# A change to a kernel

A Trainium2 kernel in raw Bass. Each change is traced through the code before it is run; then its result is given, and at the end why.

## The inputs

From the reference program:

~~~python
kernel_name = 'mk_xattn_seq_d4_seqx_r8_4ece1c'
~~~

The reference program's inputs, by name, type and shape:

~~~text
x: float32 [4, 256, 160]
ctx_768: float32 [4, 512, 96]
L0_xattn_Wq: float32 [160, 160]
L0_xattn_Wk: float32 [96, 160]
L0_xattn_Wv: float32 [96, 160]
L0_xattn_Wo: float32 [160, 160]
L0_xattn_bo: float32 [160]
L1_xattn_n1_g: float32 [160]
L1_xattn_n1_b: float32 [160]
L1_xattn_q1: float32 [160, 160]
L1_xattn_k1: float32 [160, 160]
L1_xattn_v1: float32 [160, 160]
L1_xattn_o1_w: float32 [160, 160]
L1_xattn_o1_b: float32 [160]
L1_xattn_n2_g: float32 [160]
L1_xattn_n2_b: float32 [160]
L1_xattn_q2: float32 [160, 160]
L1_xattn_k2: float32 [96, 160]
L1_xattn_v2: float32 [96, 160]
L1_xattn_o2_w: float32 [160, 160]
L1_xattn_o2_b: float32 [160]
L1_xattn_n3_g: float32 [160]
L1_xattn_n3_b: float32 [160]
L1_xattn_ff_w1: float32 [160, 1280]
L1_xattn_ff_b1: float32 [1280]
L1_xattn_ff_w2: float32 [640, 160]
L1_xattn_ff_b2: float32 [160]
L2_xattn_Wq: float32 [160, 160]
L2_xattn_Wk: float32 [96, 160]
L2_xattn_Wv: float32 [96, 160]
L2_xattn_Wq_ca: float32 [4, 160]
L2_xattn_Wk_ca: float32 [96, 160]
L2_xattn_Wv_ca: float32 [96, 160]
L2_xattn_Wout: float32 [160, 160]
L2_xattn_b_out: float32 [160]
L3_xattn_n1_g: float32 [160]
L3_xattn_n1_b: float32 [160]
L3_xattn_q1: float32 [160, 160]
L3_xattn_k1: float32 [160, 160]
L3_xattn_v1: float32 [160, 160]
L3_xattn_o1_w: float32 [160, 160]
L3_xattn_o1_b: float32 [160]
L3_xattn_n2_g: float32 [160]
L3_xattn_n2_b: float32 [160]
L3_xattn_q2: float32 [160, 160]
L3_xattn_k2: float32 [96, 160]
L3_xattn_v2: float32 [96, 160]
L3_xattn_o2_w: float32 [160, 160]
L3_xattn_o2_b: float32 [160]
L3_xattn_n3_g: float32 [160]
L3_xattn_n3_b: float32 [160]
L3_xattn_ff_w1: float32 [160, 1280]
L3_xattn_ff_b1: float32 [1280]
L3_xattn_ff_w2: float32 [640, 160]
L3_xattn_ff_b2: float32 [160]
~~~

## The kernel

This version passes the check below. Parts that the changes do not touch are left out, as marked.

~~~python
from contextlib import ExitStack
import numpy as np
import concourse.bass as bass
from concourse import mybir
F32 = mybir.dt.float32
FR = mybir.dt.float32r
ALU = mybir.AluOpType
ACT = mybir.ActivationFunctionType
AX = mybir.AxisListType
B, SQ, D = 4, 256, 160
SK, C = 512, 96
P = 128
TQ = SQ // P
DH = D // 2
FF = 4 * D
FC = FF // P
NCA = 4
NENC = SK - NCA
EPS = 1e-5
ATT = {
    0: dict(kind="cross", H=20, dh=8, sr=32, nq=SQ, nk=SK, hps=2, hpm=1),
    1: dict(kind="self", H=20, dh=8, sr=32, nq=SQ, nk=SQ, hps=2, hpm=2),
    2: dict(kind="cross", H=20, dh=8, sr=32, nq=SQ, nk=SK, hps=2, hpm=1),
    3: dict(kind="enc", H=8, dh=20, sr=64, nq=SQ, nk=NENC, hps=2, hpm=1),
    4: dict(kind="ca", H=8, dh=20, sr=64, nq=C, nk=SQ, hps=2, hpm=2),
    5: dict(kind="self", H=20, dh=8, sr=32, nq=SQ, nk=SQ, hps=2, hpm=2),
    6: dict(kind="cross", H=20, dh=8, sr=32, nq=SQ, nk=SK, hps=2, hpm=1),
}
PHASES = [(0,), (1,), (2,), (4, 3), (5,), (6,)]
WARM_UP = 4
LAST_WARM = 4
LAST_FEED = ("ff3", B - 1)
N_CONST = 8
N_BANK = 7
N_P = 8
RING = 4
RUN = 1
PV_LAG = 2
FIRST_W = 3
K_LEAD = 4
TAIL = 40
BG_LEAD = 11
M_LEAD = 8
W_MAIN = {"q0": (0, 160), "o0": (160, 320), "q3": (320, 480), "o3": (480, 640)}
W_BLOCK = {"qkv": (0, 480), "o1": (480, 640), "q2": (640, 800), "o2": (800, 960)}
W_CTX = {0: (0, 320), 3: (320, 640), "ca": (640, 960)}
BIAS = {0: 0, 1: 1, 2: 2, "ff1": 3, 3: 4, 5: 5, 6: 6, "ff3": 7}
LNS = {1: 0, 2: 1, "ff1": 2, 5: 3, 6: 4, "ff3": 5}
PHASE = {u: ph for ph, us in enumerate(PHASES) for u in us}
def instance(u, b):
    return B * PHASE[u] + b
def chunk_rows(nk, c):
    return min(P, nk - P * c)
def of(u):
    return P // ATT[u]["sr"]
def half(u, h):
    return h % of(u) // (of(u) // 2)
def same_half(u, qd):
    hs = range(4 * qd, 4 * qd + 4)
    return [[h for h in hs if half(u, h) == k] for k in range(2)]
def runs(u):
    n_c = -(-ATT[u]["nk"] // P)
    return [list(range(c, min(c + RUN, n_c))) for c in range(0, n_c, RUN)]
def items_of(u, qd):
    a, tiles = ATT[u], q_tiles(u)
    per = [[(t, rows, hs[i:i + a["hpm"]]) for i in range(0, 2, a["hpm"]) for t, rows in tiles] for hs in same_half(u, qd)]
    return [item for both in zip(per[1], per[0]) for item in both]
def q_tiles(u):
    return [(t, P) for t in range(TQ)] if ATT[u]["nq"] == SQ else [(TQ, ATT[u]["nq"])]
def merge(one, other):
    out, j = [], 0
    for i, s in enumerate(one):
        out.append(s)
        while j < (i + 1) * len(other) // len(one):
            out.append(other[j])
            j += 1
    return out + other[j:]
def ctx_keys(u, b):
    s = []
    for pair in range(2):
        s += [("kv_proj", u, b, t) for t in (2 * pair, 2 * pair + 1)]
        s += [("k_tr", u, b, pair, gg) for gg in range(3 if ATT[u]["sr"] == 32 else 2)]
    return s
def queries(u, b):
    return [("q_proj", u, b)] + [("q_tr", u, b, gg) for gg in range(3 if ATT[u]["sr"] == 32 else 2)]
def normed(tag, b):
    return [("ln", tag, b), ("norm", tag, b), ("h_tr", tag, b)]
def before(ph, b):
    if ph == 0:
        return [[("ctx_tr", b)] + ctx_keys(0, b), [("h_tr", 0, b)] + queries(0, b)]
    if ph in (1, 4):
        u = PHASES[ph][0]
        return [normed(u, b) + [("qkv_proj", u, b, t) for t in range(TQ)] + [("k_tr", u, b, 0, gg) for gg in range(3)]
                + [("q_tr", u, b, gg) for gg in range(3)]]
    if ph == 3:
        return [[("ca_q", b), ("q_tr", 4, b, 0)] + ctx_keys(3, b) + [("ca_kv", b), ("x_keys", b), ("k_tr", 4, b, 0, 0), ("k_tr", 4, b, 0, 1)],
                [("h_tr", 3, b)] + queries(3, b)]
    u = PHASES[ph][0]
    return [normed(u, b) + queries(u, b), ctx_keys(u, b)]
def behind(ph, b):
    def output(u):
        return [("x_bias", u, b)] + [("o_nat", u, b, i) for i in range(3)] + [("o_tr", u, b), ("o_proj", u, b)]
    def feed(tag):
        first = [("ln", tag, b), ("x_bias", tag, b), ("norm", tag, b), ("f_tr", tag, b)]
        if (tag, b) == LAST_FEED:
            return first + [(kind, tag, b, i) for i in range(3) for kind in ("ff_g", "ff_a")] + [("ff_o", tag, b)]
        return (first + [("ff_g", tag, b, i) for i in range(3)] + [("gelu", tag, b)]
                + [("ff_a", tag, b, i) for i in range(3)] + [("ff_o", tag, b)])
    if ph == 3:
        return [("x_bias", 3, b), ("o_nat", 3, b, 0), ("o_tr", 3, b), ("c_o", b), ("o_proj", 3, b)]
    steps = output(PHASES[ph][0])
    return steps + feed("ff1") if ph == 2 else steps + feed("ff3") + [("store", b)] if ph == 5 else steps
def last_rows(b):
    return [("o_nat", 4, b, 0), ("c_tr", b), ("c_q", b), ("c_s", b), ("c_norm", b), ("c_p", b)]
def rounded_weights(k):
    return [(kind, k, part) for part in range(2) for kind in ("w_in", "w_high", "w_low")]
def plan():
    quads, slots, span = [], [], []
    for ph, us in enumerate(PHASES):
        for b in range(B):
            first = len(slots)
            for u in us:
                a = ATT[u]
                n_c = -(-a["nk"] // P)
                for qd in range(a["H"] // 4):
                    n, start = len(quads), len(slots)
                    for c in range(n_c):
                        for k, heads in enumerate(same_half(u, qd)):
                            slots.append(dict(n=n, u=u, b=b, c=c, heads=heads, last=c == n_c - 1 and k == 1))
                    quads.append(dict(n=n, b=b, u=u, qd=qd, start=start, n_c=n_c, first=start == first, slots=list(range(start, len(slots))),
                                      items=items_of(u, qd)))
            span.append((first, len(slots)))
    due = {}
    def put(s, rank, step):
        due[step] = (s, rank, len(due))
    for q in quads:
        n, s0 = q["n"], q["start"]
        w = FIRST_W if q["first"] else len(quads[n - 1]["slots"])
        hi = s0 - M_LEAD
        lo = hi - w
        m = len(q["items"])
        if ATT[q["u"]]["sr"] == 32:
            put(lo - K_LEAD, 0, ("kdma", n))
        for i in range(m):
            put(lo + (i * w) // m, 1, ("max", n, i))
        put(hi, 2, ("negm", n))
        put(hi, 3, ("mtr", n))
        for i, cs in enumerate(runs(q["u"])):
            last = max(s for s in q["slots"] if slots[s]["c"] == cs[-1])
            put(last + PV_LAG, 2, ("pv", n, i))
        put(q["slots"][-1] + PV_LAG, 3, ("oev", n))
    total = len(slots)
    lead = M_LEAD + FIRST_W + K_LEAD + 1
    stages = [[], [], [], []]
    def spread(lo, hi, steps):
        for i, step in enumerate(steps):
            put(lo + i * max(hi - lo, 1) / len(steps), 4, step)
    stages[2].append(([("ctx_tr", b) for b in range(B)], [rounded_weights(0)]))
    spread(span[0][1], span[3][1], rounded_weights(0))
    for k in range(len(PHASES) * B):
        ph, b = divmod(k, B)
        lists = before(ph, b)
        spread(span[k - 1][0] - lead if k else -80, span[k][0] - lead, spread_lists(lists))
        first = [("k_tr", 0, 0, 1, 2), ("q_tr", 0, 0, 2)] if k == 1 else []
        stages[k % 2].append((first, lists))
        last = {u: [q["n"] for q in quads if q["b"] == b and q["u"] == u][-1] for u in PHASES[ph]}
        until = span[k + 1][1] if k + 1 < len(span) else total + TAIL
        if ph == 3:
            spread(quads[last[4]]["slots"][-1] + PV_LAG + 1, span[k][1], last_rows(b))
            stages[2].append(([("oev", last[4])], [last_rows(b)]))
        spread(span[k][1] + PV_LAG + 1 - BG_LEAD, until, behind(ph, b))
        stages[3 if k == len(PHASES) * B - 1 else 2].append(([("oev", last[PHASES[ph][-1]])], [behind(ph, b)]))
        if (ph, b) == (3, B - 1):
            stages[2].append(([], [rounded_weights(1)]))
            spread(span[k][1], span[k + 2][1], rounded_weights(1))
    for s in range(total):
        put(s, -1, ("st", s))
    order, place = simulate(quads, slots, due, stages)
    return order, place, quads, slots
def takes_buffer(step):
    kind = step[0]
    if kind in ("kv_proj", "qkv_proj", "k_tr", "x_keys"):
        u, b = (4, step[1]) if kind == "x_keys" else step[1:3]
        last = kind == "k_tr" and step[4] == (1 if ATT[u]["sr"] == 64 else 2)
        return "ks", (u, b, step[3] // 2 if kind == "kv_proj" else step[3] if kind == "k_tr" else 0), last
    if kind in ("w_in", "w_high", "w_low"):
        return "gate", step[1:], kind == "w_low"
    if kind in ("ff_g", "gelu", "ff_a", "ff_o"):
        return None if step[1:3] == LAST_FEED else ("gate", step[2], kind == "ff_o")
    if kind == "ca_q" or kind == "q_tr" and step[1] == 4:
        return "qs_ca", step[1] if kind == "ca_q" else step[2], kind == "q_tr"
    if kind in ("q_proj", "q_tr") and step[1] == 3:
        return "qs_enc", step[2], kind == "q_tr" and step[3] == 1
    if kind in ("c_tr", "c_q", "c_s", "c_norm", "c_p", "c_o") or kind == "o_nat" and step[1] == 4:
        return "c", step[2 if kind == "o_nat" else 1], kind == "c_o"
    return None
def ring_places(quads):
    own = [q["n"] for q in quads if ATT[q["u"]]["sr"] == 32]
    return {n: (i % RING, i // RING, own[i - RING] if i >= RING else None) for i, n in enumerate(own)}
def spread_lists(lists):
    return merge(*lists) if len(lists) == 2 else lists[0]
def cost(step, quads):
    kind = step[0]
    act = lambda *ns: [("act", sum(60 + 0.834 * n for n in ns))]
    dve = lambda *ns: [("dve", sum(60 + 1.05 * n for n in ns))]
    f32 = lambda n: 1.67 * n
    if kind in ("kdma", "max", "negm", "mtr", "pv", "oev", "st"):
        q = [q for q in quads if step[1] in q["slots"]][0] if kind == "st" else quads[step[1]]
        u = q["u"]
        a = ATT[u]
        nq, nk, groups = a["nq"], a["nk"], 4 * a["sr"] // P
    elif kind in ("kv_proj", "k_tr", "q_tr", "q_proj", "qkv_proj", "o_nat") and len(step) > 2:
        a = ATT[step[1]]
        n_g = a["H"] * a["sr"] // P
    if kind == "kdma":
        return 0, [("dma", 2600)]
    if kind == "low":
        return 0, dve(*{"kv_proj": [160], "qkv_proj": [160, 160], "q_proj": [320], "ca_q": [160], "f_tr": [256, 256]}[step[1][0]])
    if kind == "max":
        rows = a["hpm"] * nk
# ... lines 221 to 227 left out
    if kind == "pv":
        return len(runs(u)[step[2]]) * nq * 1.57, []
    if kind == "oev":
        return 0, act(nq)
    if kind in ("k_tr", "q_tr"):
        if step[1] == 4 and kind == "q_tr":
            return 4 * TR, act(4 * C)
        n = min(2, n_g - 2 * step[-1])
        return 2 * n * TR, act(n * SQ)
    if kind == "o_nat":
        n = len(parts_of(step[1], step[3]))
        return n * TR, dve(4 * n, 32 * n, LINK)
    if kind in ("ff_g", "ff_a"):
        n = min(2, FC - 2 * step[3])
        return n * 4 * 107, (act if kind == "ff_g" else dve)(*n * [SQ])
    return {
        "ctx_tr": (4 * TR, act(32, 512)), "kv_proj": (f32(320), act(320, 160)),
        "q_proj": (f32(640), act(640)), "qkv_proj": (f32(960), act(320, 320, 160)),
        "h_tr": (4 * TR, act(256, 256)), "f_tr": (4 * TR, act(512)), "o_tr": (4 * TR, act(256, 256)),
        "o_proj": (f32(640), dve(320)), "ln": (0, [("dve", 760), ("pool", 910)]), "norm": (0, dve(200, 200) if step[1] not in ("ff1", "ff3") else dve(160, 160, 160, 160, 128)),
        "w_in": (0, [("dma", 3000)]), "w_high": (0, act(FC * SQ)), "w_low": (0, dve(FC * SQ)),
        "x_bias": (0, [("pool", 821)]), "x_keys": (0, act(640, 320) + dve(320)),
        "gelu": (0, [("act", 3700)]), "ff_o": (f32(10 * D), dve(320)), "ca_q": (f32(160), act(320)),
        "ca_kv": (350, dve(32, 32, 160)), "c_tr": (2 * TR, act(96, 96)), "c_q": (f32(4 * 96), act(96, 96)),
        "c_s": (f32(64), dve(32, 32) + act(32)), "c_norm": (0, dve(32, 8, 32)), "c_p": (f32(256), act(256)), "c_o": (f32(512), dve(256, 256)),
        "store": (0, []),
    }[kind]
LINK = 60
TR = 109
HANDOFF = 210
MODE = 95
ENTER = {"rows": 195, "full": 195, "columns": 92}
STALL = 60
DMA_LATENCY = 2000
HORIZON = 12000
PATIENCE = 800
OTHERS = 0.1
def read_out(q):
    if q["qd"] or q["b"] < 2 and PHASE[q["u"]] == 0:
        return []
    ph, b = divmod(instance(q["u"], q["b"]) - 2, B)
    if q["u"] == 4:
        return [("o_nat", 4, b, 0)] if ph == 3 else []
    u = PHASES[ph][-1]
    return [("o_nat", u, b, 0 if u == 3 else 2)]
def simulate(quads, slots, due, stages):
    streams = [[("st", s) for s in range(len(slots))], [], [], []]
    places = ring_places(quads)
    for q in quads:
        n = q["n"]
        streams[1] += [("kdma", n)] * (n in places) + [("max", n, i) for i in range(len(q["items"]))] + [("negm", n)]
        streams[2].append(("mtr", n))
        streams[3] += [("pv", n, i) for i in range(len(runs(q["u"])))] + [("oev", n)]
    last_of, last_quad = {}, {}
    for q in quads:
        last_quad[instance(q["u"], q["b"])] = q
    for step in due:
        if step[0] in ("k_tr", "q_tr"):
            last_of[step[:3]] = step
    pv_of = {}
    for q in quads:
        for i, cs in enumerate(runs(q["u"])):
            for s in q["slots"]:
                if slots[s]["c"] in cs:
                    pv_of[s] = ("pv", q["n"], i)
    def free(step, k):
        if k < 0:
            return []
        q = last_quad[k]
        if step[0] == "k_tr" and ATT[q["u"]]["sr"] == 32:
            return [("max", q["n"], len(q["items"]) - 1)]
        return [("oev", q["n"])]
    def needs(step):
        if step[0] == "q_tr" and step[1] == 4:
            return data_needs(step) + ([("oev", max(q["n"] for q in quads if q["u"] == 4 and q["b"] == step[2] - 2))] if step[2] >= 2 else [])
        return data_needs(step) + (free(step, instance(4 if step[0] == "x_keys" else step[1], step[1 if step[0] == "x_keys" else 2])
                                        - (2 if step[0] == "k_tr" else 3))
                                   if step[0] in ("kv_proj", "qkv_proj", "x_keys", "k_tr", "q_tr") else [])
    def data_needs(step):
        kind = step[0]
        if kind == "kdma":
            q = quads[step[1]]
            before = places[q["n"]][2]
            return [last_of["k_tr", q["u"], q["b"]]] + ([("st", quads[before]["slots"][-1])] if before is not None else [])
        if kind == "max":
            q = quads[step[1]]
            return [last_of["q_tr", q["u"], q["b"]], ("kdma", q["n"]) if q["n"] in places else last_of["k_tr", q["u"], q["b"]]]
        if kind == "negm":
            return [("max", step[1], len(quads[step[1]]["items"]) - 1)] + ([("mtr", step[1] - 1)] if step[1] else [])
# ... lines 317 to 321 left out
        if kind == "pv":
            cs = runs(quads[step[1]]["u"])[step[2]]
            return ([("st", max(s for s in quads[step[1]]["slots"] if slots[s]["c"] == cs[-1]))]
                    + ([("oev", step[1] - 1)] if step[1] and step[2] == 0 else []))
        if kind == "oev":
            return [("pv", step[1], len(runs(quads[step[1]]["u"])) - 1)] + read_out(quads[step[1]])
        if kind == "kv_proj":
            return [("ctx_tr", step[2])]
        if kind == "k_tr":
            u, b, pr = step[1:4]
            return [("x_keys", b)] if u == 4 else [("low", ("qkv_proj", u, b, 1))] if ATT[u]["kind"] == "self" else [("low", ("kv_proj", u, b, 2 * pr + 1))]
        if kind == "q_tr":
            u, b = step[1:3]
            return [("low", ("ca_q", b) if u == 4 else ("qkv_proj", u, b, 1) if ATT[u]["kind"] == "self" else ("q_proj", u, b))]
        if kind in ("q_proj", "qkv_proj"):
            return [("h_tr", step[1], step[2])]
        if kind == "o_tr":
            return [("o_nat", step[1], step[2], i) for i in range(1 if step[1] == 3 else 3)]
        if kind == "o_proj":
            return [("c_o", step[2]) if step[1] == 3 else ("o_tr", *step[1:]), ("x_bias", *step[1:])]
        if kind == "h_tr":
            tag, b = step[1:]
            return [("norm", tag, b)] if tag in LNS else [("ff_o", "ff1", b)] if tag == 3 else []
        if kind in ("ln", "x_bias"):
            return [(*ROWS_FROM[step[1]], step[2])] if step[1] else []
        if kind == "norm":
            return [("ln", *step[1:])]
        if kind == "low":
            return [step[1]]
        if kind == "f_tr":
            return [("norm", *step[1:])] + ([("ff_o", "ff3", B - 2)] if step[1:] == LAST_FEED else [])
        if kind in ("ff_g", "ff_a"):
            return [("low", ("f_tr", *step[1:3])), ("w_low", 0 if step[1] == "ff1" else 1, 1)]
        if kind == "gelu":
            return [("ff_g", *step[1:], i) for i in range(3)]
        if kind == "ff_o":
            return [("ff_a", *step[1:], i) for i in range(3)]
        if kind == "x_keys":
            return [("ff_o", "ff1", step[1])]
        if kind == "ca_kv":
            return [("ctx_tr", step[1])] + ([("c_o", step[1] - 2)] if step[1] >= 2 else [])
        chain = {"c_tr": ("o_nat", 4, step[1], 0), "c_q": ("c_tr", step[1]), "c_s": ("c_q", step[1]),
                 "c_norm": ("c_s", step[1]),
                 "c_p": ("c_norm", step[1]), "c_o": ("c_p", step[1]), "store": ("ff_o", "ff3", step[1])}
        return [chain[kind]] if kind in chain else []
    info = {}
    def facts(step):
        if step not in info:
            pe, after = cost(step, quads)
            side = None
            if step[0] == "st":
                side = half(slots[step[1]]["u"], slots[step[1]]["heads"][0])
            if step[0] == "max":
                side = half(quads[step[1]]["u"], quads[step[1]]["items"][step[2]][2][0])
            shape = "rows" if step[0] in ("st", "max") else "columns" if step[0] == "pv" else "full"
            info[step] = (needs(step), pe, after, shape, side, takes_buffer(step), due.get(step, (-10**6, 0, 0)), banks_of(step))
        return info[step]
    class State:
        def __init__(self, other=None):
            self.past = other.past if other else {}
            self.done = dict(other.done) if other else {}
            self.heads = list(other.heads) if other else [0] * len(streams)
            self.stage = list(other.stage) if other else [0] * len(stages)
            self.chains = [[list(c) for c in a] for a in other.chains] if other else [[] for _ in stages]
            self.low = list(other.low) if other else []
            self.held = dict(other.held) if other else {}
            self.clock = dict(other.clock) if other else dict(pe=0, act=0, dve=0, pool=0, dma=0)
# ... lines 389 to 392 left out
        def at(self, step):
            return self.done[step] if step in self.done else self.past.get(step)
        def firsts(self):
            for p, queue in enumerate(stages):
                if (all(c[1] == len(c[0]) for c in self.chains[p]) and self.stage[p] < len(queue)
                        and all(self.at(x) is not None for x in queue[self.stage[p]][0])):
# ... lines 399 to 403 left out
            for p, chains in enumerate(self.chains):
                for j, (c, at) in enumerate(chains):
                    if at < len(c):
                        yield c[at], ("chain", p, j)
            for step in self.low:
                yield step, ("low", step)
        def choices(self):
            out = []
            for step, home in list(self.firsts()):
                need, pe, _, shape, side, lock, rank, banks = facts(step)
                times = [self.at(x) for x in need]
                if None in times or lock and self.held.get(lock[0]) not in (None, lock[1]):
                    continue
                start = max(times, default=0)
# ... lines 418 to 426 left out
                        continue
                    ready = [x for x in open_at if x[0] <= max(start, seen)]
                    t, bank = max(ready) if ready else min(open_at)
                    start = max(start, t)
                key = (max(start, seen), rank) if pe else (max(start, self.clock["pe"]), (-10**6, 0, 0))
                out.append((key, start, free, home, step, bank))
            return out
        def take(self, choice):
            _, start, free, home, step, bank = choice
            _, pe, after, shape, side, lock, _, _ = facts(step)
            if home[0] == "stream":
                self.heads[home[1]] += 1
            elif home[0] == "chain":
                self.chains[home[1]][home[2]][1] += 1
            else:
                self.low.remove(step)
            if lock:
                self.held[lock[0]] = None if lock[2] else lock[1]
            t = start
            if pe:
                begin = max(start + (STALL if start > free - 100 and shape != "columns" else 0), free)
                self.mode, t = shape, begin + pe
                if shape == "rows":
                    self.lanes[side], self.clock["pe"] = t, begin + (pe / 2 if step[0] == "st" else 0)
                else:
                    self.lanes, self.clock["pe"] = [t, t], t
                self.work += pe / 2 if shape == "rows" else pe
            for eng, ns in after:
                t = self.clock[eng] = max(t + HANDOFF, self.clock[eng]) + ns
                self.work += OTHERS * ns
            self.done[step] = t + (DMA_LATENCY if step[0] in ("kdma", "w_in") else HANDOFF)
            if step[0] in LOW:
                self.low.append(("low", step))
            if bank is not None:
                self.banks[bank] = ("low", step) if step[0] in LOW else step
        def worth(self, choice):
            ahead = State(self)
            begin = max(self.lanes)
            ahead.take(choice)
            while max(ahead.lanes) < begin + HORIZON:
                left = ahead.choices()
                if not left:
                    break
                ahead.take(min(left, key=lambda c: c[0]))
            return (ahead.work - self.work) / (max(ahead.lanes) - begin)
    state, order, place = State(), [], {}
    while True:
        left = state.choices()
        if not left:
            return order, place
        best = min(left, key=lambda c: c[0])
        if facts(best[4])[1]:
            first = {}
            for c in sorted(left, key=lambda c: c[0]):
                if facts(c[4])[1] and c[0][0] <= best[0][0] + PATIENCE:
                    first.setdefault(facts(c[4])[3], c)
            if len(first) > 1:
                best = max(first.values(), key=state.worth)
        state.take(best)
        state.past.update(state.done)
        state.done = {}
        order.append(best[4])
        if best[5] is not None:
            place[best[4]] = best[5]
SPARE = {"ctx_tr", "kv_proj", "k_tr", "q_proj", "q_tr", "qkv_proj", "o_nat", "o_tr", "o_proj", "h_tr", "ff_g", "ff_a",
         "ff_o", "f_tr", "ca_q", "ca_kv", "c_tr", "c_q", "c_s", "c_p", "c_o", "mtr"}
BANKED = SPARE | {"st", "max"}
def banks_of(step):
    return range(N_BANK) if step[0] in BANKED else ()
LOW = {"kv_proj", "qkv_proj", "q_proj", "ca_q", "f_tr"}
SIGNALS = {
    "negm_ready": {"negm"},
    "out_full": {"pv_last"}, "out_taken": {"oev"}, "k_high": {"kv_proj", "x_keys", "qkv_proj"}, "x_split": {"x_keys"},
    "q_high": {"q_proj", "ca_q"}, "f_high": {"f_tr"}, "up_high": {"w_high"}, "up_ready": {"w_low"}, "x_biased": {"x_bias"}, "var_ready": {"ln"},
    "rstd_ready": {"ln"}, "xn_ready": {"norm"}, "gate_ready": {"gelu"}, "c_exp": {"c_s"}, "c_probs": {"c_norm"},
}
ROWS_FROM = {1: ("o_proj", 0), 2: ("o_proj", 1), "ff1": ("o_proj", 2), 3: ("ff_o", "ff1"), 5: ("o_proj", 3),
             6: ("o_proj", 5), "ff3": ("o_proj", 6)}
def parts_of(u, i):
    if u == 4:
        return [(qd, 0, C) for qd in range(2)]
    if u == 3:
        return [(qd, t, P) for t in range(TQ) for qd in range(2)]
    return [(qd, i, P) for qd in range(4)] if i < 2 else [(4, t, P) for t in range(TQ)]
def build(nc, io):
    order, place, quads, slots = plan()
    value, seen, turn, uses = {}, {}, {}, N_BANK * [0]
    for step in order:
# ... lines 515 to 517 left out
        for name, by in SIGNALS.items():
            if kinds & by:
                seen[name] = seen.get(name, 0) + 1
                value[name, step] = seen[name]
        if step[0] in BANKED:
            turn[step] = (place[step], uses[place[step]])
            uses[place[step]] += 1
    with ExitStack() as ctx:
        def sb(name, shape, dt=F32):
            return ctx.enter_context(nc.sbuf_tensor(name, shape, dt))
        def sem(name):
            return ctx.enter_context(nc.semaphore(name))
        pv_ps = ctx.enter_context(nc.psum_tensor("pv_ps", [P, 512], F32))
        bank_ps = [ctx.enter_context(nc.psum_tensor(f"bank_ps{i}", [P, 512], F32)) for i in range(N_BANK)]
# ... lines 532 to 543 left out
        identr = sb("identr", [P, P], FR)
        spread = sb("spread", [C, SQ])
        kmask = sb("kmask", [DH, 2, 32])
        vmask = sb("vmask", [32, D])
        halfpow = sb("halfpow", [P, TQ])
        def two(name, shape, dt=F32):
            return B // 2 * [sb(f"{name}{i}", shape, dt) for i in range(2)]
        def three(name, shape, dt=F32):
            return [sb(f"{name}{i}", shape, dt) for i in range(3)]
# ... lines 553 to 597 left out
        S = {name: sem(name) for name in SIGNALS}
# ... lines 599 to 603 left out
        s_ident, s_wc = sem("ident_in"), sem("context_weights_in")
        s_ca = [sem(f"last_rows_in{b}") for b in range(B)]
        s_blk = [sem(f"block_weights{i}") for i in range(2)]
        s_used = sem("probs_used")
# ... lines 608 to 619 left out
        def side(u, h):
            k = half(u, h)
            return slice(64 * k, 64 * k + 64)
        def key_op(n, h):
            u, b = quads[n]["u"], quads[n]["b"]
            g = h // of(u)
            if n in places:
                return ring[side(u, h), places[n][0], h % 2, :]
            if u == 4:
                return (kca[b][:, g, :] if g < 2 else kdense[b][:, 4, (g - 2) * SQ:(g - 1) * SQ])[side(u, h), :]
            return kdense[b][side(u, h), g, :]
        def query_rows(u, b, h):
            return query_op(u, b)[side(u, h), h // of(u), :]
        used_after, count = {}, 0
        for step in order:
            if step[0] == "pv":
                for s in quads[step[1]]["slots"]:
                    if slots[s]["c"] in runs(quads[step[1]]["u"])[step[2]]:
                        if slots[s]["last"]:
                            used_after[s] = (S["out_full"], step[1] + 1)
                        else:
                            count += 1
                            used_after[s] = (s_used, count)
        def query_op(u, b):
            return qTc[b] if ATT[u]["kind"] == "ca" else qT[instance(u, b) % 3]
        def new_sums(step):
            if step[0] not in ("kv_proj", "qkv_proj") or step[3]:
                return None
            k = instance(step[1], step[2])
            if k < 3 or ATT[step[1]]["dh"] == ATT[PHASES[(k - 3) // B][0]]["dh"]:
                return None
            return k
        sums_set = {}
        for step in order:
            if new_sums(step) is not None:
                sums_set[new_sums(step)] = len(sums_set) + 1
        def values(u, b):
            return (v20 if ATT[u]["dh"] == 8 else v8)[instance(u, b) % 3]
        def ends(tag, b):
            return b == B - 1 and tag in (6, "ff3")
        def hidden(tag, b):
            return hT_in[b]
        def natural(tag, b):
            return out_natural(tag, b) if tag in ("ff1", "ff3") else nat_in[b][:, :, :]
        def out_hidden(tag, b):
            return hT_in[B - 1] if ends(tag, b) else hT_out
        def out_natural(tag, b):
            return nat_end if ends(tag, b) else nat_out[:, :, :]
        def biased(tag, b):
            return nat_in[B - 2] if ends(tag, b) else xb
        def gate_of(tag, b):
            return gate_end if ends(tag, b) else gate
        def moments(tag, b):
            i = 2 if tag in ("ff1", "ff3") and not ends(tag, b) else b % 2
            return stats[i], mv[i], rstd[i]
        def taken(eng, step):
            b, k = turn[step]
            eng.wait_ge(bank_taken[b], k + 1)
        def query_stack(u, b):
            return qs20[b] if ATT[u]["sr"] == 32 else qs8
        def block_in(eng, u, b):
            eng.wait_ge(s_blk[0 if u in (1, 2) else 1], 64)
        def wts(name, lo=0, hi=None):
            a, b = W_BLOCK[name]
            return slice(a + lo, a + hi if hi is not None else b)
        def context_in(sp, b):
            sp.dma_start(ctx_n[b], io["ctx"][b].rearrange("(t r) c -> r t c", r=P)).then_inc(s_in[b], 16)
        def rows_in(sp, b):
            sp.dma_start(x[b][:, :, :], io["x"][b].rearrange("(t r) d -> r t d", r=P)).then_inc(s_x[b], 16)
        with nc.Block() as block:
            @block.sync
            def _(sp):
                def block_weights(k):
                    sp.dma_start(wb[:, :, :], io["w_blk"][k % 2]).then_inc(s_blk[k], 16)
                    for dst, src in ((wd, "w_down"), (wbc, "w_blkc")):
                        sp.dma_start(dst[:, :], io[src][k % 2]).then_inc(s_blk[k], 16)
                    sp.dma_start(ff_ln[:, :, :], io["ff_ln"][k:k + 1].broadcast_to([P, 2, D])).then_inc(s_blk[k], 16)
                def last_rows_in(b):
                    sp.dma_start(ca_n[b][:, :], io["ctx"][b][NENC:SK, :]).then_inc(s_ca[b], 16)
                context_in(sp, 0)
# ... lines 700 to 709 left out
                for dst, src in ((lncols, "lncols"), (kmask, "kmask")):
                    sp.dma_start(dst[:, :, :], io[src]).then_inc(s_w, 16)
                for dst, src in ((cols, "cols"), (wqca, "w_qca"), (spread, "spread"), (vmask, "vmask")):
                    sp.dma_start(dst[:, :], io[src]).then_inc(s_w, 16)
                for b in range(2):
                    last_rows_in(b)
                block_weights(0)
                sp.wait_ge(s_zero, 1)
                for step in order:
                    if step[0] == "kdma":
                        n = step[1]
                        u, b, qd = quads[n]["u"], quads[n]["b"], quads[n]["qd"]
                        a = ATT[u]
                        taken(sp, [s for s in order if s[0] == "k_tr" and s[1] == u and s[2] == b][-1])
                        at, _, before = places[n]
                        if before is not None:
                            at_b, k = turn["st", quads[before]["slots"][-1]]
                            sp.wait_ge(bank_full[at_b], k + 1)
                        for j in range(4):
                            rows = slice(32 * j, 32 * j + 32)
                            sp.dma_start(ring[rows, at, j % 2, 0:a["nk"]].bitcast(F32),
                                         kdense[b][rows, qd, 0:a["nk"]].bitcast(F32)).then_inc(ring_in[at], 16)
                    elif step == ("ff_o", "ff1", B - 1):
                        taken(sp, step)
                        block_weights(1)
                    elif step[0] == "w_in":
                        _, k, part = step
                        if part:
                            sp.wait_ge(S["up_ready"], value["up_ready", ("w_low", k, part - 1)])
                        elif k:
                            taken(sp, ("o_proj", 3, B - 1))
                        else:
                            for b in range(1, B):
                                taken(sp, ("ctx_tr", b))
                        sp.dma_start(gate_cols, io["w_up"][k, part]).then_inc(s_up, 16)
                    elif step[0] == "ca_q" and step[1] + 2 < B:
                        taken(sp, step)
                        last_rows_in(step[1] + 2)
                    elif step[0] == "store":
                        b = step[1]
                        taken(sp, ("ff_o", "ff3", b))
                        sp.dma_start(io["out"][b].rearrange("(t r) d -> r t d", r=P), x[b][:, :, :]).then_inc(s_out, 16)
                sp.wait_ge(s_out, 16 * B)
            @block.tensor
            def _(pe):
                def take(step):
                    b, k = turn[step]
                    if k:
                        pe.wait_ge(bank_taken[b], k)
                    return bank_ps[b], bank_full[b]
                def two_part(out, lhs, rhs):
                    pe.matmul(out, lhs[:, 0, :], rhs[:, 0, :], start=True, stop=False)
                    return pe.matmul(out, lhs[:, 1, :], rhs[:, 1, :], start=False, stop=True)
                def keep_clock(n):
                    for _ in range(n):
                        pe.matmul(pv_ps[:, :], ident[:, :], probs[:, N_P - 1, :], start=True, stop=True)
                pe.wait_ge(s_warm, 1)
                for _ in range(WARM_UP):
                    pe.matmul(bank_ps[0][:, :], probs[:, 0, 0:P], probs[:, 0, :], start=True, stop=True)
                for step in order:
                    kind = step[0]
                    if kind == "st":
                        s = step[1]
                        sl = slots[s]
                        n, u, b, c = sl["n"], sl["u"], sl["b"], sl["c"]
                        a = ATT[u]
                        if s == quads[n]["start"]:
                            taken(pe, ("mtr", n))
# ... lines 778 to 784 left out
                    elif kind == "max":
# ... lines 786 to 789 left out
                        if i == 0:
                            last = [s for s in order if s[0] == "q_tr" and s[1] == u and s[2] == b][-1]
                            taken(pe, last)
                            if n in places:
                                pe.wait_ge(ring_in[places[n][0]], 64 * (places[n][1] + 1))
# ... lines 795 to 815 left out
                    elif kind == "pv":
# ... lines 817 to 824 left out
                        if k == 0 and qd == 0:
                            last = [s for s in order if s[0] in ("kv_proj", "qkv_proj", "x_keys") and
                                    (s[1:3] == (u, b) if s[0] != "x_keys" else (u == 4 and s[1] == b))][-1]
                            pe.wait_ge(S["k_high"], value["k_high", last])
                            if instance(u, b) in sums_set:
                                pe.wait_ge(s_sums, sums_set[instance(u, b)])
                        for s in mine:
                            c = slots[s]["c"]
                            kr = chunk_rows(a["nk"], c)
                            for i, h in enumerate(slots[s]["heads"]):
                                j = h % 4
                                v = values(u, b)[0:kr, c + (4 if u == 4 else 0), h, :]
                                mm = pe.matmul(pv_ps[32 * j:32 * j + a["dh"] + 1, 0:a["nq"]], v,
                                               probs[0:kr, s % N_P, i * a["nq"]:(i + 1) * a["nq"]],
                                               start=(c == 0), stop=(c == n_c - 1), tile_position=(0, 32 * j))
                            if slots[s]["last"]:
                                mm.then_inc(S["out_full"], 1)
                            else:
                                mm.then_inc(s_used, 1)
                    elif kind == "ctx_tr":
                        b = step[1]
                        bank, full = take(step)
# ... lines 847 to 852 left out
                    elif kind == "kv_proj":
                        _, u, b, t = step
                        bank, full = take(step)
                        if t == 0:
                            taken(pe, ("ctx_tr", b))
                            if (u, b) == (0, 0):
                                pe.wait_ge(s_wc, 16)
# ... lines 860 to 924 left out
                    elif kind == "qkv_proj":
# ... lines 926 to 930 left out
                        two_part(bank[:, 0:480], hT_in[b][:, :, ts], wb[:, :, wts("qkv")]).then_inc(full, 1)
                    elif kind == "ca_q":
                        b = step[1]
                        bank, full = take(step)
                        pe.wait_ge(s_ca[b], 16)
                        pe.matmul(bank[0:C, 0:D], ca_n[b][:, :], wqca[:, :], start=True, stop=True).then_inc(full, 1)
                    elif kind == "q_tr":
# ... lines 938 to 942 left out
                        else:
                            taken(pe, ("ca_q", b) if u == 4 else ("q_proj", u, b))
                        ng = ATT[u]["H"] // of(u)
                        nq = ATT[u]["nq"]
# ... lines 947 to 952 left out
                    elif kind == "o_nat":
                        _, u, b, i = step
                        bank, full = take(step)
                        last = [q["n"] for q in quads if q["u"] == u and q["b"] == b][-1]
                        pe.wait_ge(S["out_taken"], last + 1)
                        for k, (qd, t, rows) in enumerate(parts_of(u, i)):
                            src = oTc[b][:, qd, :] if u == 4 else oT[b][:, qd, t * P:(t + 1) * P]
# ... lines 960 to 987 left out
                    elif kind in ("ff_g", "ff_a"):
                        _, tag, b, i = step
                        bank, full = take(step)
                        taken(pe, ("f_tr", tag, b))
                        pe.wait_ge(S["up_ready"], value["up_ready", ("w_low", 0 if tag == "ff1" else 1, 1)])
                        for k, m in enumerate(range(2 * i, min(2 * i + 2, FC))):
                            lo = (FF if kind == "ff_g" else 0) + m * P
# ... lines 995 to 1035 left out
                    elif kind == "c_p":
                        b = step[1]
                        bank, full = take(step)
                        pe.wait_ge(S["c_probs"], value["c_probs", ("c_norm", b)])
                        pe.matmul(bank[0:32, 0:SQ], cs[:, :], spread[:, :], start=True, stop=True).then_inc(full, 1)
                    elif kind == "c_o":
                        b = step[1]
# ... lines 1043 to 1046 left out
            def filled(eng, step):
                b, k = turn[step]
                eng.wait_ge(bank_full[b], k + 1)
                return bank_ps[b], bank_taken[b]
            def high_slots(stack, t0, t1, rows, dh, which):
                step = 2 * dh if which == "k" else dh
                v = stack[0:rows, t0:t1, :, 0:3 * dh].rearrange("p t h (s d) -> p (t h) s d", s=3)
                return v[:, :, 0:3:2, :] if which == "k" else v[:, :, 0:2, :]
            @block.scalar
            def _(act):
                def split_high(stack, t0, t1, rows, dh, which, src):
                    out = high_slots(stack, t0, t1, rows, dh, which)
                    n = (t1 - t0) * (D // dh)
                    v = src.rearrange("p (h d) -> p h d", d=dh).unsqueeze(2).broadcast_to([rows, n, 2, dh])
                    return nc.scalar.activation(out, v, ACT.Copy)
# ... lines 1062 to 1069 left out
                for step in order:
# ... lines 1071 to 1075 left out
                    if kind == "st":
# ... lines 1077 to 1083 left out
                        nc.scalar.activation(probs[0:kr, s % N_P, 0:w], bank[0:kr, 0:w], ACT.Exp,
                                             scale=float(a["dh"]) ** -0.5).then_inc(free, 1)
                    elif kind == "oev":
                        n = step[1]
                        u, b, qd = quads[n]["u"], quads[n]["b"], quads[n]["qd"]
# ... lines 1089 to 1199 left out
            def _(dve):
# ... lines 1201 to 1209 left out
                def link(ins):
                    links[0] += 1
                    ins.then_inc(dve_link, 1)
                    dve.wait_ge(dve_link, links[0])
                def split_low(stack, t0, t1, rows, dh, which, src):
                    lo = dh if which == "k" else 2 * dh
                    high = stack[0:rows, t0:t1, :, 0:dh].rearrange("p t h d -> p (t h) d").bitcast(F32)
                    out = stack[0:rows, t0:t1, :, lo:lo + dh].rearrange("p t h d -> p (t h) d")
                    return nc.vector.tensor_tensor(out, src.rearrange("p (h d) -> p h d", d=dh), high, ALU.subtract)
                def step_low(step):
# ... lines 1220 to 1238 left out
                    else:
                        _, u, b = step
                        dve.wait_ge(S["q_high"], value["q_high", step])
                        ins = split_low(query_stack(u, b), 0, TQ, P, ATT[u]["dh"], "q", bank[:, 0:TQ * D])
                    ins.then_inc(done, 1)
                for step in order:
                    kind = step[0]
# ... lines 1246 to 1267 left out
                    elif kind == "mtr":
# ... lines 1269 to 1273 left out
                        q = query_op(u, b)[:, g0:g1, :].rearrange("p g q -> p (g q)")
                        nc.vector.tensor_tensor(q, bank[:, 0:(g1 - g0) * nq], q.bitcast(F32), ALU.add).then_inc(done, 1)
                    elif kind == "low":
                        step_low(step[1])
                    elif kind == "w_low":
                        _, k, part = step
                        dve.wait_ge(S["up_high"], value["up_high", ("w_high", k, part)])
                        if part == 0:
                            ins = nc.vector.tensor_tensor(up[:, 1, :], gate_cols, up[:, 0, :].bitcast(F32), ALU.subtract)
# ... lines 1283 to 1320 left out
                    elif kind == "o_nat":
# ... lines 1322 to 1334 left out
                        if u == 3:
                            for t in range(TQ):
                                ins = nc.vector.tensor_tensor(nat[:, t, 0:D].rearrange("p (h d) -> p h d", d=dh),
                                                              v[:, 8 * t:8 * t + 8, 0:dh], inv[:, 8 * t:8 * t + 8, :], ALU.mult)
                            ins.then_inc(done, 1)
                        elif u == 4 or i < 2:
                            nc.vector.tensor_tensor(out, v[:, :, 0:dh], inv, ALU.mult).then_inc(done, 1)
                        else:
                            for t in range(TQ):
                                ins = nc.vector.tensor_tensor(nat[:, t, P:D].rearrange("p (h d) -> p h d", d=dh),
                                                              v[:, 4 * t:4 * t + 4, 0:dh], inv[:, 4 * t:4 * t + 4, :], ALU.mult)
                            ins.then_inc(done, 1)
                    elif kind in ("o_proj", "ff_o"):
                        _, u, b = step
                        bank, done = filled(dve, step)
                        dve.wait_ge(S["x_biased"], value["x_biased", ("x_bias", u, b)])
                        nc.vector.tensor_tensor(x[b][:, :, :].rearrange("p t d -> p (t d)"), bank[:, 0:TQ * D],
                                                biased(u, b)[:, :, :].rearrange("p t d -> p (t d)"), ALU.add).then_inc(done, 1)
                    elif kind == "ff_a":
                        _, tag, b, i = step
# ... lines 1355 to 1359 left out
                        for k, m in enumerate(range(2 * i, min(2 * i + 2, FC))):
                            c = (0 if tag == "ff1" else 2 * FC) + m
                            g = gate_of(tag, b)[:, m, :]
                            ins = nc.vector.scalar_tensor_tensor(out=g, in0=bank[:, k * SQ:(k + 1) * SQ],
                                                                 scalar=cols[:, c:c + 1], in1=g,
                                                                 op0=ALU.add, op1=ALU.mult)
                        ins.then_inc(done, 1)
                    elif kind == "ca_kv":
                        b = step[1]
# ... lines 1369 to 1371 left out
                        for i in range(2):
                            nc.vector.tensor_tensor(kbd[b][:, i, :].rearrange("p (h k) -> p h k", h=8),
                                                    bank[0:DH, 8 * i:8 * i + NCA].unsqueeze(1).broadcast_to([DH, 8, NCA]),
                                                    kmask[:, i, :].rearrange("p (h k) -> p h k", h=8), ALU.mult)
                        nc.vector.tensor_tensor(vbd[b][:, :], bank[0:32, 64:64 + D], vmask[:, :], ALU.mult).then_inc(done, 1)
                    elif kind == "c_s":
                        bank, done = filled(dve, step)
# ... lines 1379 to 1381 left out
                        link(nc.vector.tensor_reduce(cmax[:, :], v, AX.X, ALU.max))
                        nc.vector.tensor_tensor(cv, v, spread_h, ALU.subtract).then_inc(done, 1)
                    elif kind == "c_norm":
                        cv = cs[:, :].rearrange("p (h k) -> p h k", h=8)
# ... lines 1386 to 1390 left out
                    elif kind == "c_o":
# ... lines 1392 to 1394 left out
                        hv = hT_out[0:DH, :, :].rearrange("p i q -> p (i q)")
                        nc.vector.tensor_tensor(hv, bank[0:DH, :], hv, ALU.add).then_inc(done, 1)
            @block.gpsimd
            def _(pool):
# ... lines 1399 to 1440 left out
def kernel(**inputs):
# ... lines 1442 to 1451 left out
    def halves(a):
        return a.reshape(2, DH, -1).transpose(1, 0, 2)
    def rows(a):
        return np.concatenate([a, np.zeros((P - a.shape[0], *a.shape[1:]), a.dtype)])
# ... lines 1456 to 1479 left out
    io = {k: nc.dram_tensor("in_" + k, v.shape, mybir.dt.from_np(v.dtype), kind="ExternalInput").ap() for k, v in arrays.items()}
    io["out"] = nc.dram_tensor("out_rows", (B, SQ, D), F32, kind="ExternalOutput").ap()
# ... lines 1482 to 1485 left out
~~~

## The check

Each version is built for the chip and then run in the instruction-level simulator with its race detector on. The run must end, and the outputs must be finite and agree with the reference within bounds. A version can fail by a data race, a semaphore race, a deadlock, NaN or inf, wrong values, a read of memory that it has not written, or a refusal by the build. The simulator fills memory that was never written with NaN and refuses most reads of bytes that still belong to an earlier tile.

## Change 1, to the kernel above

~~~diff
--- before.py
+++ after.py
@@ -30,6 +30,7 @@
 WARM_UP = 4
 LAST_WARM = 4
 LAST_FEED = ("ff3", B - 1)
+BLOCK_AT = [(0, 1), (4, 0)]
 N_CONST = 8
 N_BANK = 7
 N_P = 8
@@ -155,8 +156,6 @@
     def spread(lo, hi, steps):
         for i, step in enumerate(steps):
             put(lo + i * max(hi - lo, 1) / len(steps), 4, step)
-    stages[2].append(([("ctx_tr", b) for b in range(B)], [rounded_weights(0)]))
-    spread(span[0][1], span[3][1], rounded_weights(0))
     for k in range(len(PHASES) * B):
         ph, b = divmod(k, B)
         lists = before(ph, b)
@@ -169,10 +168,11 @@
             spread(quads[last[4]]["slots"][-1] + PV_LAG + 1, span[k][1], last_rows(b))
             stages[2].append(([("oev", last[4])], [last_rows(b)]))
         spread(span[k][1] + PV_LAG + 1 - BG_LEAD, until, behind(ph, b))
-        stages[3 if k == len(PHASES) * B - 1 else 2].append(([("oev", last[PHASES[ph][-1]])], [behind(ph, b)]))
-        if (ph, b) == (3, B - 1):
-            stages[2].append(([], [rounded_weights(1)]))
-            spread(span[k][1], span[k + 2][1], rounded_weights(1))
+        weights = [rounded_weights(BLOCK_AT.index((ph, b)))] if (ph, b) in BLOCK_AT else []
+        for steps in weights:
+            spread(span[k][1], span[k + 1][1], steps)
+        loaded = [("ctx_tr", i) for i in range(B)] if (ph, b) == BLOCK_AT[0] else []
+        stages[3 if k == len(PHASES) * B - 1 else 2].append(([("oev", last[PHASES[ph][-1]])] + loaded, [behind(ph, b)] + weights))
     for s in range(total):
         put(s, -1, ("st", s))
     order, place = simulate(quads, slots, due, stages)
@@ -259,6 +259,7 @@
 ENTER = {"rows": 195, "full": 195, "columns": 92}
 STALL = 60
 DMA_LATENCY = 2000
+BLOCK_LATENCY = 5000
 HORIZON = 12000
 PATIENCE = 800
 OTHERS = 0.1
@@ -352,6 +353,10 @@
             return [("norm", *step[1:])] + ([("ff_o", "ff3", B - 2)] if step[1:] == LAST_FEED else [])
         if kind in ("ff_g", "ff_a"):
             return [("low", ("f_tr", *step[1:3])), ("w_low", 0 if step[1] == "ff1" else 1, 1)]
+        if kind in ("w_in", "w_high", "w_low"):
+            if kind == "w_in":
+                return [("w_low", step[1], 0) if step[2] else ("oev", max(q["n"] for q in quads if (PHASE[q["u"]], q["b"]) == BLOCK_AT[step[1]]))]
+            return [("w_in" if kind == "w_high" else "w_high", *step[1:])]
         if kind == "gelu":
             return [("ff_g", *step[1:], i) for i in range(3)]
         if kind == "ff_o":
@@ -454,7 +459,7 @@
             for eng, ns in after:
                 t = self.clock[eng] = max(t + HANDOFF, self.clock[eng]) + ns
                 self.work += OTHERS * ns
-            self.done[step] = t + (DMA_LATENCY if step[0] in ("kdma", "w_in") else HANDOFF)
+            self.done[step] = t + ({"kdma": DMA_LATENCY, "w_in": BLOCK_LATENCY}.get(step[0], HANDOFF))
             if step[0] in LOW:
                 self.low.append(("low", step))
             if bank is not None:
~~~

### Trace

1. The diff, hunk by hunk.
 - `BLOCK_AT = [(0, 1), (4, 0)]`: a new constant, the (phase, batch) after which weight block 0 and block 1 are loaded.
 - In `plan`, the stage holding `rounded_weights(0)`, gated on all four `ctx_tr`, goes, along with its `spread`.
 - In the loop over k, the separate stage for `rounded_weights(1)` after (3, B-1) goes. The weight steps become a second chain beside `behind(ph, b)`, and `loaded` gates it for (0, 1).
 - `BLOCK_LATENCY = 5000`: a number in the plan's time model.
 - In `data_needs`, `w_in`, `w_high` and `w_low` get explicit needs.
 - In `take`, a dict lookup of latency replaces the conditional.
 No tensor, bank, semaphore or engine instruction is added. What moves is the place of `w_in`, `w_high`, `w_low` in `order`, and with it the schedule of everything else. The memory touched is `gate_cols` and `up`, and the semaphores are `s_up`, `up_high`, `up_ready`.

2. Does the planner code run? `BLOCK_AT.index((ph, b))` is reached only when the pair is in the list: (0, 1) gives 0, (4, 0) gives 1. `span` is complete before the k loop. `span[k + 1]` is `span[2]` at k = 1 and `span[17]` at k = 16; there are 24 instances, so both exist. `rounded_weights(k)` yields `w_in, w_high, w_low` for part 0 and then part 1, as tuples (kind, k, part). Each step still gets one entry in `due`. The names close.

3. Do the new needs resolve? For ("w_in", 0, 0) the code takes `("oev", max(q["n"] ...))` over quads with (PHASE, b) == (0, 1): the last quad of that instance. That is the same `oev` as the stage gate. ("w_in", 0, 1) needs ("w_low", 0, 0). ("w_high", k, p) needs ("w_in", k, p), and ("w_low", k, p) needs ("w_high", k, p). All exist and all precede in the chain. No cycle arises inside the chain. For k = 1, phase 4 is (5,), so the need is the last `oev` of (5, batch 0).

4. Can the plan get stuck, so that `simulate` returns a short `order`? The stage of behind(0, 1) now waits for `ctx_tr` 0 to 3. ctx_tr(3) is the first step of a chain of before(0, 3), in `stages[1]` behind before(0, 1). before(0, 1) must be finished anyway for the last `oev` of (0, 1) to exist. ctx_tr(2) stands in `stages[0]` behind before(0, 0). Neither has a printed need on anything in `stages[2]`, and `data_needs` falls through to `[]` for `ctx_tr`.
 `read_out` makes the first `oev` of (0, 3) need o_nat(0, 1, 2), which lies behind that gate; ctx_tr(3) does not need that `oev`. The first `oev` of (0, 2) needs o_nat(0, 0, 2), in the previous stage, not gated. No cycle there.

5. Can the `gate` lock jam? `takes_buffer` returns "gate" with key (k, part) for the weights, released at `w_low`. Holders of the other key form are the feeds: `ff_g` to `ff_o`, for ff1 in phase 2 and ff3 in phase 5, except `LAST_FEED`. The companion chains are behind(0, 1) and behind(4, 0): `x_bias`, `o_nat`, `o_tr`, `o_proj` only, none of which takes "gate". Stages in `stages[2]` run one after another, by `all(c[1] == len(c[0]) ...)`, so block 0 is complete before behind(2, 0) and block 1 before behind(5, 0). This closes.

6. The sync queue for block 0, part 0: `for b in range(1, B): taken(sp, ("ctx_tr", b))`. Are all three steps earlier in `order`? The removed stage gated them, and `loaded` restores the gate on the stage that now holds `w_in`. So the wait is on steps already issued by PE and their evacuating engine. For part 1 the wait is `value["up_ready", ("w_low", 0, 0)]` = 1, and w_low(0, 0) precedes in the chain.

7. The sync queue for block 1, part 0: `taken(sp, ("o_proj", 3, B - 1))`. Does that step precede? behind(3, 3) ends in `o_proj`, its stage was appended at k = 15, and the new chain's stage at k = 16. Stage order places it earlier. Part 1 waits for `up_ready` 3, the increment of w_low(1, 0). Every printed wait therefore points backwards in one global order that all engines walk, so no wait loop follows.

8. Does the load of block 1 overwrite `up` or `gate_cols` while ff1 still uses them? The last ff1 readers are PE `ff_g`, `ff_a`, `ff_o` for batch 3. They precede o_proj(3, 3) on PE in `order`, and the Trainium skill's TensorE page states that matmuls start and complete in program order. `taken` on o_proj(3, 3) needs its DVE evacuation, which follows the matmul's completion, so the DMA comes after all of them. `w_high` overwrites `up` after that DMA. The condition is the same wait as before, merely later.

9. Does the later load of block 0 collide with another use of `gate_cols`? The wait on three `ctx_tr` indicates that context rows are the earlier tenant. The allocation lines are left out, so other tenants cannot be named. The first printed writers of gate after it are the feed's `gate_of` uses, from phase 2; PE `ff_g` waits for `value["up_ready", ("w_low", 0, 1)]` = 2. By then both parts have been read by `w_low`, on DVE, so the feed's first overwrite is ordered.

10. Are the semaphore values still right? `value` is counted along the new `order`: up_ready 1, 2 for block 0, and 3, 4 for block 1; up_high likewise. All increments of up_ready come from DVE in chain order. `s_up` gets 16 per `w_in`; can two be in flight together? Part 1 waits for w_low of part 0, which follows the landing of part 0. Block 1 part 0 waits for o_proj(3, 3), behind ff1, which needed up_ready 2. Only one is ever in flight, so the mixed-increment hazard that the Trainium skill's DMA page warns about does not arise.

11. Does ff1 see `up` before it is written? `data_needs` for `ff_g` has ("w_low", 0, 1), and PE waits up_ready 2. For ff3 the need is ("w_low", 1, 1), value 4, placed four batches earlier. This closes.

12. What does removal of the early stage loosen? behind(0, 0) used to stand after all `ctx_tr` and the weights; now it needs only the last `oev` of (0, 0). Its steps write `xb`, `nat_out`, `hT_out`, `x[0]`. o_nat has `out_taken`, and o_proj's evacuation has `x_biased`. Whether any of those buffers shares bytes with context rows 1 to 3 is decided in the left-out allocations. SP's printed waits on `ctx_tr` belong only to `w_in`, so the shared tenant appears to be `gate_cols`: 5 * 256 = 1280 words per partition against 3 * 4 * 96 = 1152. Nothing printed points to a fault.

13. Interleaving of the weights with output steps on ACT and DVE: `link` counts in emitted order, and bank uses are recounted through `turn`. PSUM banks are taken by no weight step, as `BANKED` omits them. The reshuffled order still obeys the same needs and locks.

14. Weighing. No certain fault was met. The riskiest access is the `w_in` DMA into `gate_cols` at its new places. Block 0 is closed by `taken(sp, ("ctx_tr", b))` with `loaded` keeping it backward, and block 1 by `taken(sp, ("o_proj", 3, B - 1))`. What remains is a hazard that only the old order hid, in the unprinted allocations; a race would be its likeliest form. The forecast is a pass.

Verdict before the run: it passes the check (chance of passing: 82 in 100).

### Result

The version deadlocked.

~~~text
DeadlockException: Deadlock detected!
simulate(): machine quiescent with 9 timeline(s) still parked — deadlock:
  Core 0: PE waits for SP, SP waits for ACT, ACT waits for PE.
  Core 0: PE is stuck at I-4435 (EventSemaphore, just before kernel.py:805): ring_in0 (Sem130) is 768 and must be >= 832. SP I-372 (DMACopy, kernel.py:735) would add 16, but comes 2 instructions after I-369, where SP is stuck; 51 more instructions would add to it.
  Core 0: SP is stuck at I-369 (DMACopy, kernel.py:703): bank_taken3 (Sem126) is 125 and must be >= 126. ACT I-11832 (Activation, kernel.py:1187) would add 1, but comes 2 instructions after I-11829, where ACT is stuck; 183 more instructions would add to it.
  Core 0: ACT is stuck at I-11829 (EventSemaphore, just before kernel.py:1098): out_full (Sem101) is 45 and must be >= 46. PE I-4448 (Matmult, kernel.py:842) would add 1, but comes 10 instructions after I-4435, where PE is stuck; 70 more instructions would add to it.
  Core 0: DVE is stuck at I-15166 (TensorReduce, kernel.py:1257): bank_full2 (Sem118) is 119 and must be >= 120. PE I-4436 (Matmult, kernel.py:805) would add 1, but comes 1 instruction after I-4435, where PE is stuck; 187 more instructions would add to it.
  Core 0: PL is stuck at I-17294 (TensorScalarPtr, kernel.py:1428): var_ready (Sem110) is 8 and must be >= 9. DVE I-15182 (BNS
~~~

## Trying a fix

SP's line 703, five lines lower than before the change, is the copy in `last_rows_in`, issued at a `ca_q` step. Its `taken` needs `bank_taken3` 126. `ca_q` is in `LOW`: its bank is freed by the later step `("low", step)`, likely on DVE, so the ACT instruction named is likely a later use. PE wants `ring_in0` 832 = 64 * 13, quad 48, whose copies stand behind SP's wait. DVE waits for that `max` product; ACT for `out_full` 46, behind it on PE. The order is thus `ca_q`, `kdma` 48, `max` 48, then the low step. The moved weight chains reshuffled `order` into this; the message is cut at the pool's wait. The reload must be issued where its bank is freed. The other printed SP waits name steps released at their own place.

~~~diff
--- before.py
+++ after.py
@@ -748,7 +748,7 @@
                                 taken(sp, ("ctx_tr", b))
                         sp.dma_start(gate_cols, io["w_up"][k, part]).then_inc(s_up, 16)
-                    elif step[0] == "ca_q" and step[1] + 2 < B:
-                        taken(sp, step)
-                        last_rows_in(step[1] + 2)
+                    elif step[0] == "low" and step[1][0] == "ca_q" and step[1][1] + 2 < B:
+                        taken(sp, step[1])
+                        last_rows_in(step[1][1] + 2)
                     elif step[0] == "store":
                         b = step[1]
~~~

At the low step the wait points to work already placed, so `kdma` 48 no longer stands behind a future release. The low step still precedes `ca_q` of batch b + 2: `q_tr` needs it, and `qs_ca` is held until `q_tr`. The number of copies, their semaphores and the plan stay the same. A left-out wait with the same slip, or a race at the new places of `w_in`, could still show; a pass is the likelier outcome. Chance of passing: 80 in 100.

The patched version passed the check.

The run confirms that the wait moved to the `ca_q` low step ends the deadlock, and no second fault showed; the patched version was not run on a chip. It cures the fault and keeps the whole change. It gives up only an earlier place for the reload on SP's queue. The "must" of the try is too strong: as far as the printed lines show, a wait at the `ca_q` step on `bank_full`, which the matmul that reads `ca_n[b]` increments, would also point to work already placed (not run). That the low step runs on DVE is printed; that it frees the bank rests partly on left-out lines of `step_low`.

## Why change 1 failed

The rule comes from the code: where every wait on an in-order queue sits no earlier than the step that signals it, in the one `order` that all engines walk, and the waits inside each single step form no loop themselves, no loop of waits can close; an earlier wait deadlocks when that step cannot be reached without work queued behind the wait. For `ca_q` that step is the low step, where `step_low` ends in `ins.then_inc(done, 1)`. Before the change the SP lines were the same, and no printed wait protected them; likely the old order merely put no harmful `kdma` and `max` between the two steps. A chip would be harmed: the Trainium skill's hang page lists unsatisfiable semaphore waits as a cause of hangs (not run).

The trace in hindsight. Step 7 went wrong: "Every printed wait therefore points backwards in one global order". Only the `w_in` waits had been checked. The `elif step[0] == "ca_q"` branch of the same sync loop was never visited. `LOW`, with "ca_q" in it, and `self.low.append(("low", step))` show that the release is a step of its own. For PE, `data_needs` puts `q_tr` after that low step; nothing does the same for SP's `kdma`.

Step 13 ("still obeys the same needs and locks") was too weak, because no need or lock covered this pair. Step 4 tested the planner for getting stuck, not the emitted queues. Step 14's guess at a race as the likeliest remaining fault was wrong, as was its choice of the `w_in` DMA as the riskiest access. It also put the remaining hazard in the unprinted allocations, while the early wait stands in the printed sync loop. Step 1 said that the schedule of everything else moves, but then listed only `s_up`, `up_high` and `up_ready`; the waits on `bank_taken` and `ring_in`, where SP and PE stuck, were left out.

To carry over. When a change re-plans one order that every engine walks, check each wait on each queue against the position of the step that increments it, above all where a release is a separate, later step such as "low". A wait placed too early may have passed only because of the old order.
